# A change to a kernel

A Trainium2 kernel in Tile for eight cores. Each change is traced through the code before it is run; then its result is given, and at the end why.

## The reference

~~~python
import numpy as np
import jax
import jax.numpy as jnp
def _softmax(x, axis=-1):
    return jax.nn.softmax(x, axis=axis)
def _gelu(x):
    return jax.nn.gelu(x, approximate=True)
def _silu(x):
    return jax.nn.silu(x)
def _sigmoid(x):
    return jax.nn.sigmoid(x)
def _layernorm(x, axis=-1, eps=1e-5):
    m = jnp.mean(x, axis=axis, keepdims=True)
    v = jnp.var(x, axis=axis, keepdims=True)
    return (x - m) / jnp.sqrt(v + eps)
def _scatter_add(tgt, idx, src, axis=0):
    return tgt.at[idx].add(src)
def _segment_sum(src, seg, n):
    return jax.ops.segment_sum(src, seg, n)
kernel_name = 'mk_rec_standalone_d1_rec_572006'
def setup_float32(seed: int = 0):
    np.random.seed(seed)
    _w = jnp.asarray
    def _rec_inputs():
        import jax
        import jax.numpy as jnp
        _rk = jax.random.key(0)
        r_x = -0.000520686 + 1.00062 * jax.random.normal(jax.random.fold_in(_rk, 1), (1024, 512), jnp.float32)
        return r_x
    r_x = _rec_inputs()
    def _L0_rec_setup():
        import jax, jax.numpy as jnp
        import numpy as np
        FEATURE_SIZE = 512
        MODEL_SIZE = 512
        EMBEDDING_SIZE = 64
        BATCH = 4096
        key = jax.random.key(0)
        k_x, k_w, k_lw, k_lb = jax.random.split(key, 4)
        x = jax.random.normal(k_x, (BATCH, FEATURE_SIZE), dtype=jnp.float32)
        weight = jax.random.uniform(k_w, (EMBEDDING_SIZE, FEATURE_SIZE, MODEL_SIZE), dtype=jnp.float32)
        bound = 1.0 / np.sqrt(FEATURE_SIZE)
        lin_w = jax.random.uniform(k_lw, (MODEL_SIZE, FEATURE_SIZE), dtype=jnp.float32, minval=-bound, maxval=bound)
        lin_b = jax.random.uniform(k_lb, (MODEL_SIZE,), dtype=jnp.float32, minval=-bound, maxval=bound)
        return {'x': x, 'weight': weight, 'lin_w': lin_w, 'lin_b': lin_b}
    _L0_rec_all = _L0_rec_setup()
    _L0_rec_in = {k: v for k, v in _L0_rec_all.items() if k in ('weight', 'lin_w', 'lin_b', )}
    del _L0_rec_all
    return {
        "r_x": r_x,
        "L0_rec_weight": _L0_rec_in["weight"],
        "L0_rec_lin_w": _L0_rec_in["lin_w"],
        "L0_rec_lin_b": _L0_rec_in["lin_b"],
    }
def reference_float32(r_x, L0_rec_weight, L0_rec_lin_w, L0_rec_lin_b):
    import jax
    import jax.numpy as jnp
    def _L0_rec_ref(x, weight, lin_w, lin_b):
        import jax, jax.numpy as jnp
        import numpy as np
        FEATURE_SIZE = 512
        MODEL_SIZE = 512
        EMBEDDING_SIZE = 64
        BATCH = 4096
        out_lin = x @ lin_w.T + lin_b
        xv = jnp.einsum('bf,efm->bem', x, weight)
        zp = jnp.einsum('bf,efm->bem', jnp.square(x), jnp.square(weight))
        interaction = 0.5 * jnp.sum(jnp.square(xv) - zp, axis=1)
        return out_lin + interaction
    y = _L0_rec_ref(r_x, L0_rec_weight, L0_rec_lin_w, L0_rec_lin_b)
    return y
def setup_inputs():
    return {k: jnp.asarray(v).astype(jnp.bfloat16) for k, v in setup_float32(0).items()}
def reference(**inputs):
    out = reference_float32(**{k: v.astype(jnp.float32) for k, v in inputs.items()})
    return jax.tree.map(lambda v: v.astype(jnp.bfloat16), out)
~~~

## The kernel

This version passes the check below.

~~~python
from concourse import mybir
from concourse.masks import make_identity
BF = mybir.dt.bfloat16
F32 = mybir.dt.float32
ALU = mybir.AluOpType
ACTF = mybir.ActivationFunctionType
ENG = mybir.EngineType
M = 64
E = 64
NB = 8
EC = 8
NC = E // EC
WP = ((4, 5), (6, 7), (2, 3))
W_READY = (13200, 15100, 17100, 18700, 20300, 21900, 23500, 25100)
def input_shard_spec():
    ax = ("core_a", "core_b", "hbm")
    return {
        "L0_rec_weight": (None, None, ax),
        "L0_rec_lin_w": (ax, None),
        "L0_rec_lin_b": (ax,),
    }
def kernel(tc, ins, outs):
    nc = tc.nc
    x, w, lw, lb = (ins[k] for k in ("r_x", "L0_rec_weight", "L0_rec_lin_w", "L0_rec_lin_b"))
    out = outs[0]
    with (
        tc.sbuf_pool(name="const", bufs=1) as cp,
        tc.sbuf_pool(name="work", bufs=3) as wp,
        tc.sbuf_pool(name="squares", bufs=10) as gp,
        tc.sbuf_pool(name="mid", bufs=6) as mp,
        tc.sbuf_pool(name="w2", bufs=5) as qp,
        tc.psum_pool(name="ps", bufs=7) as pp,
        tc.psum_pool(name="ps1", bufs=1) as pp1,
    ):
        ident = cp.tile([128, 128], BF, name="ident")
        half = cp.tile([128, 128], BF, name="half")
        zt = cp.tile([128, 256], BF, name="zt")
        xb = [cp.tile([128, 512], BF, name=f"xb{t}") for t in range(NB)]
        wt = [cp.tile([128, EC, 4, M], BF, name=f"wt{k}") for k in range(NC)]
        tw = [[cp.tile([128, EC, 2, M], BF, name=f"tw{g}_{i}") for i in range(4)] for g in range(len(WP))]
        lwn = cp.tile([M, 512], BF, name="lwn")
        bias = cp.tile([128, M], BF, name="bias")
        xT = [cp.tile([128, 4, 128], BF, name=f"xT{t}") for t in range(NB)]
        x2T = [cp.tile([128, 4, 128], BF, name=f"x2T{t}") for t in range(NB)]
        sx = [[cp.tile([128, 2, 128], BF, name=f"sx{i}_{j}") for j in range(4)] for i in range(NB // 2)]
        lwT = cp.tile([128, 4, M], BF, name="lwT")
        s2 = cp.tile([128, 4, M], BF, name="s2")
        wacc = cp.tile([128, 4 * M], F32, name="wacc")
        xp = [cp.tile([128, 4, 128], BF, name=f"xp{t}") for t in range(NB // 2)]
        accb = cp.tile([128, 4, M], BF, name="accb")
        r2 = cp.tile([128, NB, M], F32, name="r2")
        res = cp.tile([128, NB, M], BF, name="res")
        every = cp.tile([128, NB, 8, M], BF, name="every")
        lz = pp1.tile([128, NB, M], F32, name="lz")
        tiny = cp.tile([128, 1], F32, name="tiny")
        V = nc.vector
        xv = x.rearrange("(t p) f -> t p f", p=128)
        def load_w(k, a, b):
            nc.sync.dma_start(
                out=wt[k][:, a:b].rearrange("p e c m -> p e (c m)"),
                in_=w[k * EC + a:k * EC + b].rearrange("e (p c) m -> p e (c m)", c=4),
            )
        def load_x(t):
            nc.sync.dma_start(out=xb[t][:], in_=xv[t])
        V.memset(zt[:], 0.0)
        V.memset(wacc[:], 0.0)
        def loads():
            load_x(0)
            load_w(0, 0, 2)
            load_w(0, 2, 4)
            load_x(1)
            load_w(0, 4, 8)
            load_x(2)
            load_w(1, 0, EC)
            load_x(3)
            for k in range(2, NC):
                load_w(k, 0, EC)
                if k == 3:
                    nc.sync.dma_start(out=lwn[:], in_=lw[:, :])
                    nc.sync.dma_start(out=bias[:], in_=lb[None, :].to_broadcast([128, M]))
            for t in range(4, NB):
                load_x(t)
        make_identity(nc, ident[:])
        nc.gpsimd.tensor_scalar_mul(half[:], ident[:], 0.5)
        clk = {"pe": 11800.0, "dve": 11800.0, "act": 11800.0, "pool": 12300.0, "dma": 27300.0}
        chains = []
        later = []
        STEAL = 400.0
        room = [450.0]
        LAT = 200.0
        DEP = 127.0
        class Chain:
            def __init__(self, ops, ready, gate, prio):
                self.ops, self.ready, self.gate, self.prio = list(ops), ready, gate, prio
            def one(self):
                eng, cost, fn, *more = self.ops.pop(0)
                start = max(clk[eng], self.ready)
                fn()
                clk[eng] = start + cost
                gap = more[0]() if more else DEP if self.ops and self.ops[0][0] == eng else LAT
                self.ready = clk[eng] + gap
                if not self.ops and self in chains:
                    chains.remove(self)
        def push(ops, ready=None, gate=None, prio=5):
            ch = Chain(ops, clk["pe"] if ready is None else ready, gate, prio)
            chains.append(ch)
            return ch
        def force(ch):
            while ch.ops:
                ch.one()
        def now(eng, run, cost, ready, fn):
            run(ready)
            fn()
            clk[eng] = max(clk[eng], ready) + cost
            return clk[eng]
        def dve_now(cost, ready, fn):
            return now("dve", lambda u: run_chains("dve", u - 150), cost, ready, fn)
        def act_now(cost, ready, fn):
            return now("act", run_act, cost, ready, fn)
        def run_chains(eng, until):
            while True:
                ok = [c for c in chains if c.ops[0][0] == eng and (c.gate is None or c.gate())]
                hit = [c for c in ok if c.ready <= clk[eng]]
                if hit:
                    ch = min(hit, key=lambda c: c.prio)
                elif ok:
                    ch = min(ok, key=lambda c: c.ready)
                if not ok or max(clk[eng], ch.ready) >= until:
                    if until > 1e8 or not spare(eng, until):
                        return
                    continue
                ch.one()
        def spare(eng, until):
            if eng == "pool":
                return until > clk[eng] and (w_half(eng) or xsq_one(eng))
            it = min(later, key=lambda c: c[0]) if later else None
            if it and max(clk["dve"], it[0]) < until - 300 and clk["act"] > max(clk["dve"], it[0]) + STEAL:
                later.remove(it)
                clk["dve"] = max(clk["dve"], it[0]) + 335
                it[1]("dve", clk["dve"])
                return True
            if x2c and max(clk["dve"], x2c[0][1]) < until - 335:
                return xsq_one("dve")
            return False
        def run_act(until):
            while True:
                it = min(later, key=lambda c: c[0]) if later else None
                start = max(clk["act"], it[0]) if it else until
                if start < until:
                    later.remove(it)
                    clk["act"] = start + 520
                    it[1]("act", clk["act"])
                elif not (until - clk["act"] > room[0] and until < 1e8 and w_half("act")):
                    return
        def tick(dt):
            clk["pe"] += dt
            run_act(clk["pe"])
            run_chains("dve", clk["pe"])
            run_chains("pool", clk["pe"])
        def drain():
            while later or chains:
                n = len(later) + sum(len(c.ops) for c in chains)
                run_act(1e9)
                run_chains("dve", 1e9)
                run_chains("pool", 1e9)
                assert n > len(later) + sum(len(c.ops) for c in chains)
        def dma_add(out_ap, in_ap, ns=728):
            def result():
                clk["dma"] = max(clk["dma"], clk["pool"] + 300) + ns
                return clk["dma"] + 1000 - clk["pool"]
            return ("pool", 540, lambda: nc.gpsimd.dma_start(out=out_ap, in_=in_ap, accum_op=ALU.add), result)
        def transpose_x(t):
            ps = pp.tile([128, 512], F32, name="mm")
            pt = ps[:].bitcast(BF)[:, 0:512].rearrange("p (c b) -> p c b", c=4)
            for c in range(4):
                nc.tensor.transpose(pt[:, c], xb[t][:].rearrange("b (p c) -> b c p", c=4)[:, c, :], ident[:])
            if t == 0:
                V.tensor_copy(xT[t][:, 0:2], pt[:, 0:2])
                V.tensor_copy(xT[t][:, 2:4], pt[:, 2:4])
            else:
                dve_now(331, clk["pe"] + LAT, lambda: V.tensor_copy(xT[t][:], pt))
            xsq(t, 12300 if t < 2 else clk["pe"] + 1000)
        def xsq(t, ready):
            x2c.append([t, ready])
        x2c = []
        def xsq_one(eng, always=False):
            start = max(clk[eng], clk["pe"] - 600)
            if not x2c or (start < x2c[0][1] and not always):
                return False
            t, ready = x2c.pop(0)
            (nc.gpsimd if eng == "pool" else V).tensor_mul(x2T[t][:], xT[t][:], xT[t][:])
            clk[eng] = max(start, ready) + (1107 if eng == "pool" else 335)
            return True
        def transpose_x_by_dma(t):
            def f():
                nc.gpsimd.tensor_copy(xp[t - 4][:], xb[t][:].rearrange("b (p c) -> b c p", c=4))
                nc.sync.dma_start_transpose(out=xT[t][:], in_=xp[t - 4][:].rearrange("b c p -> b (c p)"))
            return ("pool", 571, f, lambda: 2600)
        pend = {t: [] for t in range(NB)}
        first = {}
        done = [0] * NB
        def mms(t, k, dst, a=0, b=EC):
            for c in range(4):
                nc.tensor.matmul(dst, xT[t][:, c, :], wt[k][:, a:b, c, :], start=c == 0, stop=c == 3)
        class Group:
            def __init__(self):
                self.tile = gp.tile([128, 4, EC, M], BF, name="g")
                self.given = self.filled = 0
        def slot(t):
            if not pend[t] or pend[t][-1].given == 4:
                pend[t].append(Group())
            g = pend[t][-1]
            g.given += 1
            return g, g.tile[:, g.given - 1]
        def mark(t):
            done[t] += 1
        seen = {NB - 2: [], NB - 1: []}
        added = {NB - 2: 0, NB - 1: 0}
        def last_tiles(t, ap, ready):
            got = seen[t]
            got.append(ap)
            n = len(got)
            acc = got[0]
            def add(src):
                V.tensor_add(acc, acc, src)
                added[t] += 1
            if t == NB - 2 and n > 1:
                push([("dve", 335, lambda: add(ap))], ready + LAT, lambda: added[t] == n - 2, 2)
            elif n == 2:
                push([("dve", 335, lambda: add(ap))], ready + LAT)
            elif n in (4, 6):
                a = got[n - 2]
                push([
                    ("pool", 1107, lambda: nc.gpsimd.tensor_add(a, a, ap)),
                    ("dve", 335, lambda: add(a)),
                ], ready + LAT, None, 1)
                if n == 6:
                    push(
                        [("dve", 202, lambda: (V.tensor_add(accb[:], acc[:, 0:4], acc[:, 4:8]), mark(t)))],
                        None, lambda: added[t] == 3, 1,
                    )
        def squared(t, place, ready):
            group, ap = place
            if t >= NB - 2:
                last_tiles(t, ap, ready)
                return
            group.filled += 1
            if group.filled < 4:
                return
            g = group.tile
            halve = dma_add(g[:, 0:2], g[:, 2:4])
            if t not in first:
                first[t] = g, push([halve], ready + LAT)
            else:
                g1, ch = first[t]
                s = [None]
                def both():
                    s[0] = mp.tile([128, EC, M], BF, name="s")
                    V.tensor_add(s[0][:], g1[:, 0], g1[:, 1])
                fold = [halve, dma_add(g1[:, 0:2], g[:, 0:2])]
                if t in (4, 5):
                    fold = [
                        ("dve", 602, lambda: V.tensor_add(g[:, 0:2], g[:, 0:2], g[:, 2:4])),
                        ("dve", 602, lambda: V.tensor_add(g1[:, 0:2], g1[:, 0:2], g[:, 0:2])),
                    ]
                push(
                    [*fold, ("dve", 335, both)] + final_ops(t, s),
                    max(ready + LAT, ch.ready), lambda: not ch.ops, 4,
                )
        def square(t, src, ready):
            sq = slot(t)
            end = act_now(478, ready, lambda: nc.scalar.activation(sq[1], src, ACTF.Square))
            squared(t, sq, end)
        def std(t, k):
            ps = pp.tile([128, EC, M], F32, name="mm")
            mms(t, k, ps[:])
            square(t, ps[:], clk["pe"] + 1052 + LAT)
        def sums_x(i, eng):
            a1, a2 = xT[2 * i], xT[2 * i + 1]
            S1, S2, S3, S4 = sx[i]
            return [
                (eng[0], eng[1], lambda: eng[2].tensor_add(S1[:], a2[:, 0:2], a2[:, 2:4])),
                (eng[0], eng[1], lambda: eng[2].tensor_sub(S3[:], a1[:, 0:2], a2[:, 0:2])),
                (eng[0], eng[1], lambda: eng[2].tensor_sub(S2[:], S1[:], a1[:, 0:2])),
                (eng[0], eng[1], lambda: eng[2].tensor_sub(S4[:], a1[:, 2:4], S2[:])),
            ]
        DV = ("dve", 202, nc.vector)
        PL = ("pool", 623, nc.gpsimd)
        def sums_w(g):
            ka, kb = WP[g]
            T1, T2, T3, T4 = tw[g]
            b1, b2 = wt[ka], wt[kb]
            return [
                ("dve", 602, lambda: V.tensor_sub(T1[:], b2[:, :, 0:2], b1[:, :, 0:2])),
                ("dve", 602, lambda: V.tensor_sub(T3[:], b2[:, :, 2:4], b2[:, :, 0:2])),
                ("dve", 602, lambda: V.tensor_sub(T2[:], b2[:, :, 2:4], T1[:])),
                ("dve", 602, lambda: V.tensor_sub(T4[:], b1[:, :, 2:4], T2[:])),
            ]
        xs, ws = {}, {}
        def block(pairs, on_step, fill=None, early=False):
            st = [{} for _ in pairs]
            def need(g, n_s, n_t):
                i, w = pairs[g]
                for ch, left in ((xs[i], 4 - n_s), (ws[w], 4 - n_t)):
                    while len(ch.ops) > left:
                        ch.one()
                        clk["pe"] = max(clk["pe"], ch.ready)
            T1, T2 = [2 * i for i, _ in pairs], [2 * i + 1 for i, _ in pairs]
            S = [sx[i] for i, _ in pairs]
            T = [tw[w] for _, w in pairs]
            B1, B2 = ([wt[WP[w][j]] for _, w in pairs] for j in range(2))
            def bank(g, nm):
                st[g][nm] = pp.tile([128, EC, M], F32, name="mm")
            def prod(g, nm, lhs, lc, rhs, rc, first):
                ps = st[g][nm]
                for c in range(2):
                    nc.tensor.matmul(
                        ps[:], lhs[:, lc + c, :], rhs[:, :, rc + c, :], start=first and c == 0, stop=c == 1,
                        skip_group_check=True,
                    )
            def snap(g, bk, nm):
                st[g][nm] = mp.tile([128, EC, M], F32, name="snap")
                st[g][nm + "t"] = act_now(
                    478, clk["pe"] + 526 + LAT, lambda: nc.scalar.copy(st[g][nm][:], st[g][bk][:])
                )
            def combine(g, bk, nm, t):
                c = mp.tile([128, EC, M], BF, name="cm")
                end = dve_now(
                    602, max(st[g][nm + "t"], clk["pe"]) + LAT,
                    lambda: V.tensor_add(c[:], st[g][bk][:], st[g][nm][:]),
                )
                sq = slot(t)
                def sq_of(eng, e):
                    if eng == "act":
                        nc.scalar.activation(sq[1], c[:], ACTF.Square)
                    else:
                        V.tensor_mul(sq[1], c[:], c[:])
                    squared(t, sq, e)
                later.append([end + LAT, sq_of])
            late = []
            def step():
                tick(526)
                for f in late:
                    f()
                late.clear()
                on_step()
            def p1(g):
                bank(g, "A")
                prod(g, "A", xT[T1[g]], 0, B1[g], 0, True)
                snap(g, "A", "a")
                step()
            def p7(g):
                bank(g, "B")
                need(g, 2, 2)
                prod(g, "B", S[g][2], 0, T[g][2], 0, True)
                step()
            def p6(g):
                need(g, 3, 3)
                prod(g, "A", S[g][1], 0, T[g][1], 0, False)
                snap(g, "A", "b")
                step()
            def p2(g):
                bank(g, "C")
                prod(g, "C", xT[T1[g]], 2, B1[g], 2, True)
                step()
            def p5(g):
                need(g, 1, 1)
                prod(g, "A", S[g][0], 0, T[g][0], 0, False)
                snap(g, "A", "u")
                step()
            def p3(g):
                need(g, 4, 0)
                prod(g, "A", S[g][3], 0, B2[g], 2, False)
                square(T1[g], st[g]["A"][:], clk["pe"] + 526 + LAT)
                step()
            def p4(g):
                need(g, 0, 4)
                prod(g, "B", xT[T2[g]], 2, T[g][3], 0, False)
                late.append(lambda: combine(g, "B", "b", T2[g]))
                step()
            def c11(g):
                late.append(lambda: combine(g, "C", "a", T1[g]))
            def c22(g):
                late.append(lambda: combine(g, "B", "u", T2[g]))
            def plain(n):
                std(*fill[n])
                tick(1052)
            if fill:
                p1(0), plain(0), p6(0), p7(0), c11(0), p2(0), p5(0), plain(1), c22(0), p3(0), plain(2), p4(0)
                return
            p1(0), p1(1), p7(0), p7(1), p6(0), p6(1), p2(0)
            if early:
                c11(0), p5(0), p2(1)
                c22(0), p5(1)
                c11(1), p3(0)
                c22(1), p4(0), p3(1), p4(1)
                return
            c11(0), p5(0), p5(1)
            c22(0), p2(1)
            c22(1), p3(0)
            c11(1), p3(1)
            p4(0), p4(1)
        halves_left = [(k, j) for k in range(NC) for j in range(2)]
        wq = {}
        w_done = [0]
        w_sum = []
        w_chains = []
        w_prio = [8]
        w_free = [1e9] * NC
        WQ = 5
        def w_over(k):
            w_done[0] += 1
            w_free[k] = clk["dve"] + 1000
        def w_half(eng):
            if not halves_left:
                return False
            k, j = halves_left[0]
            start = max(clk[eng], clk["pe"] - 600)
            if start < max(W_READY[k], w_free[k - WQ] if k >= WQ else 0):
                return False
            clk[eng] = start
            halves_left.pop(0)
            if j == 0:
                wq[k] = qp.tile([128, EC, 4 * M], BF, name="wq"), []
            q, ends = wq[k]
            wk = wt[k][:].rearrange("p e c m -> p e (c m)")[:, 4 * j:4 * j + 4]
            if eng == "act":
                nc.scalar.activation(q[:, 4 * j:4 * j + 4], wk, ACTF.Square)
                clk[eng] += 947
            else:
                nc.gpsimd.tensor_mul(q[:, 4 * j:4 * j + 4], wk, wk)
                clk[eng] += 2073
            ends.append(clk[eng])
            if j == 1:
                h2 = wp.tile([128, 2, 4 * M], BF, name="wh2")
                h3 = wp.tile([128, 4 * M], BF, name="wh3")
                halve = ("dve", 602, lambda: V.tensor_add(q[:, 0:4], q[:, 0:4], q[:, 4:8]))
                w_chains.append(push([
                    halve if k < 4 else dma_add(q[:, 0:4], q[:, 4:8]),
                    ("dve", 335, lambda: (V.tensor_add(h2[:], q[:, 0:2], q[:, 2:4]), w_over(k))),
                    ("dve", 202, lambda: V.tensor_add(h3[:], h2[:, 0], h2[:, 1])),
                    ("dve", 335, lambda: (V.tensor_add(wacc[:], wacc[:], h3[:]), w_sum.append(k))),
                ], max(ends) + LAT, None, w_prio[0]))
            return True
        def final_ops(t, s):
            r = {}
            def halves():
                r["h"] = wp.tile([128, 4, M], BF, name="h")
                V.tensor_add(r["h"][:], s[0][:, 0:4], s[0][:, 4:8])
            def red():
                r["r"] = wp.tile([128, M], F32, name="r")
                V.tensor_reduce(
                    r["r"][:], r["h"][:].rearrange("p e m -> p m e"), axis=mybir.AxisListType.X, op=ALU.add
                )
            def scale():
                V.scalar_tensor_tensor(
                    out=r2[:, t], in0=r["r"][:], scalar=0.5, in1=bias[:], op0=ALU.mult, op1=ALU.add
                )
                done[t] = 3
            return [("dve", 202, halves), ("dve", 335, red), ("dve", 135, scale)]
        ov = out.rearrange("(t p) n -> p t n", p=128)
        def send(cc, sem, a, b):
            ev = every[:, a:b]
            cc.remote_dma_broadcast_einops(ev, res[:, a:b], remote_sem=sem, repeat="R p t f -> S p t R f")
            cc.wait_inc(sem, 16, acquire=[ev])
            nc.sync.dma_start(out=ov[:, a:b, :], in_=ev.rearrange("p t r m -> p t (r m)"))
        def finish(cc, sem, a, b):
            V.tensor_add(res[:, a:b], r2[:, a:b], lz[:, a:b])
            send(cc, sem, a, b)
        with tc.manual_schedule(engines={ENG.PE, ENG.Activation, ENG.DVE, ENG.Pool, ENG.SP}):
            loads()
            nc.scalar.activation(tiny[:], zt[:, 0:1], ACTF.Square)
            def warm(n):
                for _ in range(n):
                    nc.tensor.matmul(
                        lz[:].rearrange("p t m -> p (t m)")[:, 0:256], zt[:, 0:128], zt[:], start=True, stop=True
                    )
            warm(9)
            transpose_x(0)
            ps = pp.tile([128, EC, M], F32, name="mm")
            warm(2)
            mms(0, 0, ps[:, 0:2], 0, 2)
            mms(0, 0, ps[:, 2:4], 2, 4)
            transpose_x(1)
            mms(0, 0, ps[:, 4:8], 4, 8)
            clk["pe"] = 13700.0
            square(0, ps[:], clk["pe"] + LAT)
            transpose_x(2)
            std(1, 0)
            tick(1150)
            std(2, 0)
            tick(900)
            transpose_x(3)
            std(0, 1)
            tick(1100)
            std(3, 0)
            tick(1000)
            def stds(i, ks):
                for k in ks:
                    for t in (2 * i, 2 * i + 1):
                        std(t, k)
                        tick(1052)
            def lin_transpose():
                psl = pp.tile([128, 512], F32, name="mm")
                pl = psl[:].bitcast(BF)[:, 0:4 * M].rearrange("p (c m) -> p c m", c=4)
                for c in range(4):
                    nc.tensor.transpose(
                        pl[:, c], lwn[:].rearrange("m (p c) -> m c p", c=4)[:, c, :], ident[0:M, 0:M]
                    )
                dve_now(198, clk["pe"] + LAT, lambda: V.tensor_copy(lwT[:], pl))
            ws[2] = push(sums_w(2), 18800, None, 1)
            xs[0] = push(sums_x(0, PL), 14500, None, 1)
            xs[1] = push(sums_x(1, PL), None, None, 1)
            ws[0] = push(sums_w(0), 22000, None, 3)
            ws[1] = push(sums_w(1), 28000, None, 4)
            for t in (1, 2, 3):
                std(t, 1)
                tick(1052)
            lin_transpose()
            xch = [push([transpose_x_by_dma(t)], 26700 + 100 * t, None, 1) for t in range(4, NB)]
            def nothing():
                pass
            def plain_block(i):
                room[0] = 900.0
                block([(i, 0), (i, 1)], nothing)
                room[0] = 450.0
            def cross(w):
                room[0] = 900.0
                block([(0, w), (1, w)], nothing)
                room[0] = 450.0
            cross(2)
            cross(0)
            w_prio[0] = 2
            for ch in w_chains:
                ch.prio = 2
            for ch in xch:
                force(ch)
            for t in range(4, NB):
                xsq(t, clk["pe"])
            xs[2] = push(sums_x(2, DV), clk["pe"] + 1000, None, 4)
            xs[3] = push(sums_x(3, DV), clk["pe"] + 2000, None, 4)
            cross(1)
            std(4, 0)
            tick(1052)
            room[0] = 900.0
            block([(2, 2), (3, 2)], nothing)
            room[0] = 450.0
            with tc.collective(replica_groups=[list(range(8))], shared_outs=[every[:]], sems=4) as cc:
                plain_block(2)
                assert not halves_left
                wsc = push([
                    ("dve", 202, lambda: V.tensor_scalar_mul(s2[:].rearrange("p c m -> p (c m)"), wacc[:], -0.5)),
                ], None, lambda: len(w_sum) == NC, 0)
                i, t1, t2 = 3, 6, 7
                for t, k in ((5, 0), (4, 1), (5, 1)):
                    std(t, k)
                    tick(1052)
                if True:
                    count = [0]
                    steps = [0]
                    def skinny():
                        u = count[0]
                        count[0] += 1
                        if u >= NB:
                            return
                        clk["pe"] += 264
                        for c in range(4):
                            nc.tensor.matmul(lz[:, u], xT[u][:, c, :], lwT[:, c, :], start=c == 0, stop=False)
                        for c in range(4):
                            nc.tensor.matmul(lz[:, u], x2T[u][:, c, :], s2[:, c, :], start=False, stop=c == 3)
                    def send_part(sem, a, b):
                        assert all(d == 3 for d in done[a:b]), done
                        finish(cc, cc.sems[sem], a, b)
                    def on_step():
                        steps[0] += 1
                        if 4 < steps[0] < 9:
                            return
                        skinny()
                        if count[0] == 5:
                            push([("dve", 290, lambda: send_part(0, 0, 4))], clk["pe"] + 300, lambda: min(done[0:4]) == 3)
                        if count[0] == 8:
                            push([("dve", 203, lambda: send_part(1, 4, 6))], clk["pe"] + 300, lambda: min(done[4:6]) == 3 and len(seen[NB - 1]) > 4)
                    for ch in [*w_chains, wsc]:
                        force(ch)
                    while x2c:
                        xsq_one("pool", True)
                    block([(i, 0), (i, 1)], on_step, None, True)
                    for t, k in ((t1, 0), (t1, 1)):
                        std(t, k)
                        tick(1052)
                    fin_b = pp.tile([128, 512], F32, name="mm")
                    fin = [fin_b[:, M * j:M * j + M] for j in range(2)]
                    pre = wp.tile([128, 2, M], F32, name="pre")
                    push([("dve", 203, lambda: V.tensor_add(
                        pre[:], lz[:, t1:NB], bias[:].unsqueeze(1).to_broadcast([128, 2, M])
                    ))])
                    h6 = wp.tile([128, 4, M], BF, name="h")
                    push(
                        [("dve", 202, lambda: V.tensor_add(h6[:], seen[t1][0][:, 0:4], seen[t1][0][:, 4:8]))],
                        clk["pe"] + 1300, lambda: added[t1] == 7, 1,
                    )
                    def fin_sum(j, parts):
                        for n, p in enumerate(parts):
                            nc.tensor.matmul(fin[j], half[:], p, start=n == 0, stop=n == len(parts) - 1)
                    sq = [wp.tile([128, EC, M], BF, name="sq") for _ in range(2)]
                    ps = pp.tile([128, EC, M], F32, name="mm")
                    mms(t2, 0, ps[:])
                    act_now(478, clk["pe"] + 1052 + LAT, lambda: nc.scalar.activation(sq[0][:], ps[:], ACTF.Square))
                    tick(1052)
                    drain()
                    for a in (0, 4):
                        ps = pp.tile([128, EC, M], F32, name="mm")
                        mms(t2, 1, ps[:, a:a + 4], a, a + 4)
                        nc.scalar.activation(sq[1][:, a:a + 4], ps[:, a:a + 4], ACTF.Square)
                    fin_sum(0, [h6[:, e] for e in range(4)])
                    V.tensor_add(res[:, t1], pre[:, 0], fin[0])
                    send(cc, cc.sems[2], t1, t2)
                    parts = [accb[:, e] for e in range(4)] + [sq[0][:, e] for e in range(8)]
                    parts += [sq[1][:, e] for e in range(8)]
                    fin_sum(1, parts)
                    V.tensor_add(res[:, t2], pre[:, 1], fin[1])
                    send(cc, cc.sems[3], t2, NB)
~~~

## The check

Each version is built for the chip and then run in the instruction-level simulator with its race detector on. The run must end, and the outputs must be finite and agree with the reference within bounds. A version can fail by a data race, a semaphore race, a deadlock, NaN or inf, wrong values, a read of memory that it has not written, or a refusal by the build. The simulator fills memory that was never written with NaN and refuses most reads of bytes that still belong to an earlier tile. Tile gives a tile its slot at its first write; tiles of one tag take their slots in the order in which the code first writes them, while other ready work may be reordered; a deadlock over slots is found when the kernel is built.

## Change 1, to the kernel above

~~~diff
--- before.py
+++ after.py
@@ -558,50 +558,49 @@
                 if True:
                     count = [0]
                     steps = [0]
+                    fin = {}
                     def skinny():
                         u = count[0]
                         count[0] += 1
-                        if u >= NB:
-                            return
+                        dst = fin[u][:, 0:M] if u in fin else lz[:, u]
                         clk["pe"] += 264
                         for c in range(4):
-                            nc.tensor.matmul(lz[:, u], xT[u][:, c, :], lwT[:, c, :], start=c == 0, stop=False)
+                            nc.tensor.matmul(dst, xT[u][:, c, :], lwT[:, c, :], start=c == 0, stop=False)
                         for c in range(4):
-                            nc.tensor.matmul(lz[:, u], x2T[u][:, c, :], s2[:, c, :], start=False, stop=c == 3)
+                            nc.tensor.matmul(
+                                dst, x2T[u][:, c, :], s2[:, c, :], start=False, stop=c == 3 and u not in fin
+                            )
                     def send_part(sem, a, b):
                         assert all(d == 3 for d in done[a:b]), done
                         finish(cc, cc.sems[sem], a, b)
                     def on_step():
                         steps[0] += 1
-                        if 4 < steps[0] < 9:
+                        if 4 < steps[0] < 11 or count[0] >= 6:
                             return
                         skinny()
-                        if count[0] == 5:
+                        if steps[0] == 6:
                             push([("dve", 290, lambda: send_part(0, 0, 4))], clk["pe"] + 300, lambda: min(done[0:4]) == 3)
-                        if count[0] == 8:
+                        if steps[0] == 14:
                             push([("dve", 203, lambda: send_part(1, 4, 6))], clk["pe"] + 300, lambda: min(done[4:6]) == 3 and len(seen[NB - 1]) > 4)
                     for ch in [*w_chains, wsc]:
                         force(ch)
                     while x2c:
                         xsq_one("pool", True)
                     block([(i, 0), (i, 1)], on_step, None, True)
-                    for t, k in ((t1, 0), (t1, 1)):
-                        std(t, k)
+                    for t in (t1, t2):
+                        fin[t] = pp.tile([128, 512], F32, name="mm")
+                    for k in (0, 1):
+                        std(t1, k)
+                        skinny()
                         tick(1052)
-                    fin_b = pp.tile([128, 512], F32, name="mm")
-                    fin = [fin_b[:, M * j:M * j + M] for j in range(2)]
-                    pre = wp.tile([128, 2, M], F32, name="pre")
-                    push([("dve", 203, lambda: V.tensor_add(
-                        pre[:], lz[:, t1:NB], bias[:].unsqueeze(1).to_broadcast([128, 2, M])
-                    ))])
                     h6 = wp.tile([128, 4, M], BF, name="h")
                     push(
                         [("dve", 202, lambda: V.tensor_add(h6[:], seen[t1][0][:, 0:4], seen[t1][0][:, 4:8]))],
                         clk["pe"] + 1300, lambda: added[t1] == 7, 1,
                     )
-                    def fin_sum(j, parts):
+                    def fin_sum(t, parts):
                         for n, p in enumerate(parts):
-                            nc.tensor.matmul(fin[j], half[:], p, start=n == 0, stop=n == len(parts) - 1)
+                            nc.tensor.matmul(fin[t][:, 0:M], half[:], p, start=False, stop=n == len(parts) - 1)
                     sq = [wp.tile([128, EC, M], BF, name="sq") for _ in range(2)]
                     ps = pp.tile([128, EC, M], F32, name="mm")
                     mms(t2, 0, ps[:])
@@ -612,11 +611,11 @@
                         ps = pp.tile([128, EC, M], F32, name="mm")
                         mms(t2, 1, ps[:, a:a + 4], a, a + 4)
                         nc.scalar.activation(sq[1][:, a:a + 4], ps[:, a:a + 4], ACTF.Square)
-                    fin_sum(0, [h6[:, e] for e in range(4)])
-                    V.tensor_add(res[:, t1], pre[:, 0], fin[0])
+                    fin_sum(t1, [h6[:, e] for e in range(4)])
+                    V.tensor_add(res[:, t1], fin[t1][:, 0:M], bias[:])
                     send(cc, cc.sems[2], t1, t2)
                     parts = [accb[:, e] for e in range(4)] + [sq[0][:, e] for e in range(8)]
                     parts += [sq[1][:, e] for e in range(8)]
-                    fin_sum(1, parts)
-                    V.tensor_add(res[:, t2], pre[:, 1], fin[1])
+                    fin_sum(t2, parts)
+                    V.tensor_add(res[:, t2], fin[t2][:, 0:M], bias[:])
                     send(cc, cc.sems[3], t2, NB)
~~~

### Trace

1. The diff, in order.
   - `fin = {}` is created before `block`.
   - `skinny` picks `dst` from `fin[u]` or `lz[:, u]`, drops the `u >= NB` return, and ties the last stop to `u not in fin`.
   - `on_step` has a new early return, and the two pushes of `send_part` are keyed to `steps[0] == 6` and `steps[0] == 14`.
   - After `block`, two `mm` PSUM tiles are made, and each `std(t1, k)` is followed by `skinny()`.
   - `fin_b`, `pre` and the add of `lz[:, t1:NB]` to bias are removed.
   - `fin_sum` uses `start=False` into `fin[t][:, 0:M]`.
   - The two last adds take `fin[t]` and `bias`.

2. Indices into `fin`. During `block`, `fin` is empty, so each `skinny` writes `lz[:, u]`. Does a u of 6 or 7 reach it there? The return on `count[0] >= 6` caps u at 5. After `block`, two more calls give u = 6 and 7, both keys of `fin` (`t1, t2 = 6, 7`). There is no ninth call, so the missing `u >= NB` guard is harmless.

3. Accumulation in `fin`. For u = 6 the first matmul has `start=True`, the next seven add, and none stops. Then `fin_sum(t1, ...)` adds four with `start=False`, the last with `stop=True`. Could another start clear the bits of this bank in between? By the Trainium skill's PSUM page a start clears the whole 2 KiB bank in the written quadrants. `fin[t]` is [128, 512] F32, which is 2048 bytes, one full bank, so nobody else starts there. `fin[7]` has its own bank. The partial sums stand. Closed.

4. Values. Formerly `pre` was `lz + bias`, and `fin` held the half-weighted squares. Now one bank holds linear, s2 and squares, and bias is added once. `half` is 0.5 on the diagonal, while the linear terms enter unhalved through `lwT`, and s2 already has -0.5. The sums are equal. `V.tensor_add(res[:, t1], fin[t1][:, 0:M], bias[:])` has one PSUM input and one SBUF input, which VectorE allows. The operands are all [128, 64]. Closed.

5. Slots of `mm`, seven. The first-write order on TensorE is: `ps` of `std(6,0)`, `fin[6]`, `ps` of `std(6,1)`, `fin[7]`, then `ps` for `mms(t2, 0)`, then two more. `fin[6]` and `fin[7]` stay to the end, leaving five for the rest. Each `ps` is released by one Square on ScalarE, which does not wait on `fin`. The block's banks A, B, C of two pairs (six) are released by copies and adds. Are these emitted before a later TensorE write needs the slot? `c22(1)` runs in `late` at the next `tick`, inside `block`; the last combine, from `p4(1)`, runs inside step 14. All readers are emitted before the new tiles, so no wait circles back. Closed.

6. Inputs of the moved `skinny` calls. For u = 6, 7 they read `xT[u]`, `x2T[u]`, `lwT`, `s2`. `while x2c: xsq_one("pool", True)` and `force(ch)` over `w_chains` and `wsc` precede `block`, so all writers are emitted first. Closed.

7. Steps of `block(..., early=True)`. `step()` calls `on_step` once per product. The calls are p1, p1, p7, p7, p6, p6, p2 (steps 1 to 7), p5(0), p2(1) (8, 9), p5(1) (10), p3(0) (11), p4(0), p3(1), p4(1) (12, 13, 14). That is 14 steps.

8. The new `on_step` by hand. The line is `if 4 < steps[0] < 11 or count[0] >= 6: return`.
   - Steps 1 to 4: no return; u = 0, 1, 2, 3; count becomes 4; `steps[0] == 6` and `== 14` are false.
   - Steps 5 to 10: the first clause is true, so it returns. Step 6 is among them.
   - Step 11: u = 4, count 5. Neither push test holds.
   - Step 12: u = 5, count 6. Neither push test holds.
   - Steps 13 and 14: `count[0] >= 6`, so it returns before `if steps[0] == 14`.

   Does either push ever run? The tests stand below the return, and 6 and 14 both return above it. Neither `send_part(0, 0, 4)` nor `send_part(1, 4, 6)` is ever queued.

9. Is there another path that sends tiles 0 to 5? `finish` is called only in `send_part`, and `send_part` only in the two lambdas. The old code queued them at count 5 and count 8, both reachable after `skinny()`. The remaining sends are `send(cc, cc.sems[2], t1, t2)` and `send(cc, cc.sems[3], t2, NB)`, which cover `ov[:, 6:7]` and `ov[:, 7:8]` only. So rows 0 to 767 of `out` have no writer.

10. Does anything stop the build or run earlier? `drain()` loops while chains remain; the missing pushes only shorten the list, so its progress assert is unaffected. The assert in `send_part` is not reached. `cc.sems[0]` and `cc.sems[1]` get no increment and no wait, on every core alike, so nobody hangs on them. `res[:, 0:6]` and `every[:, 0:6]` are unwritten but also unread, since the sends slice 6:7 and 7:8. No device instruction therefore reads unwritten bytes.

11. Race of the remaining ends. `V.tensor_add(res[:, t1], ...)` reads the bank of `fin[6]` while TensorE proceeds into `fin[7]`, a different bank; the PSUM page of the Trainium skill keeps different banks clear of collision. Tile orders the read after the stop matmul by the tile dependency. Closed.

12. Weighing. The accumulation, slots, operands and inputs hold. The certain fault, on every schedule, is that six of eight output tiles are never stored. The kernel should build and end, and the output rows then still hold the fill of never-written memory, which is NaN here. The forecast is a non-finite output. Plain wrong values would follow only if the output buffer began finite, and a refused read is less likely because no instruction reads the missing bytes.

Verdict before the run: it produces NaN or inf (chance of passing: 3 in 100).

### Result

The version gave wrong values.

~~~text
AssertionError: relative error 8.263237e-01 > 2e-2
assert 0.8263236751523213 < 0.02
~~~

## Trying a fix

Step 8 found it: both pushes of `send_part` sit below the return taken at `steps[0]` 6 and 14. Rows 0 to 767 stay unsent, which the message shows as relative error 0.826 against 0.02, not NaN. Only `skinny()` must be conditional; the push tests must always be reached.

~~~diff
--- before.py
+++ after.py
@@ -576,7 +576,6 @@
                     def on_step():
                         steps[0] += 1
-                        if 4 < steps[0] < 11 or count[0] >= 6:
-                            return
-                        skinny()
+                        if not (4 < steps[0] < 11 or count[0] >= 6):
+                            skinny()
                         if steps[0] == 6:
                             push([("dve", 290, lambda: send_part(0, 0, 4))], clk["pe"] + 300, lambda: min(done[0:4]) == 3)
~~~

`skinny()` still runs at steps 1 to 4, 11 and 12, while steps 6 and 14 now queue both sends after their `lz` columns are complete. `drain()` empties the chains; `seen[NB - 1]` reaches six, so the second gate opens. The new risk is the read of `lz[:, 0:4]` beside the later write of `lz[:, 4]`, which Tile orders by bank. A fault in the separate `fin` banks could still have been hidden, but their accumulation and slots recount cleanly. Chance of passing: 91 in 100.

The patched version passed the check.

The run confirms that reaching both push tests is enough; it does not test the bank order apart, and the patched version was not run on a chip. The patch cures the fault, keeps the six calls of `skinny()` in the block and gives up nothing. "must always be reached" is too strong: each test need be reached only at its own step, 6 or 14. "The new risk" is not new: the kernel before change 1 queued that read at `count[0] == 5`, with columns 5 to 7 of `lz` still to be written.

## Why change 1 failed

The rule comes from Python's control flow: a trigger below an early return fires only at values that the return lets through. Before the change, the guard returned only at steps 5 to 8 and the pushes were keyed to `count[0]`, tested right after the `skinny()` that raised it to 5 or 8, so both were reached. A chip would be harmed as well, since the program contains no store for those rows.

The trace in hindsight. Steps 7 to 9 reach the real cause, and their counts hold. Step 5 says that copies and adds release banks A, B and C; bank A is last read by the Square that `p3` issues, which leaves its conclusion standing. Step 10 is right that nothing hangs: with `send` never called for `sems[0]` and `sems[1]`, no count is announced, and only announced counts are awaited at the end.

Step 12 went wrong: "the output rows then still hold the fill of never-written memory, which is NaN here". It carried the statement about the simulator's memory over to the kernel's output tensor, without printed code that says how `out` begins. The message disagrees: the comparison ran and returned a finite number. Step 12 itself named the alternative, wrong values "if the output buffer began finite", and ranked it second.

What the code did show is that no instruction reads the missing bytes, as step 10 found, so nothing on the device could spread NaN; only the initial content of `out` decided between NaN and plain wrong values.

To carry over. When a change re-keys triggers beneath an early return, or alters the return above them, evaluate the return at each trigger value. When output rows are never stored, treat their initial content as unknown unless it is printed.
